# A change to a kernel

A Trainium2 kernel in Tile for eight cores. Each change is traced through the code before it is run; then its result is given, and at the end why.

## The inputs

From the reference program:

~~~python
kernel_name = 'mk_seq_preln_d1_jaxref_r8_52768e'
~~~

The reference program's inputs, by name, type and shape, before any split over the cores:

~~~text
L0_attn_x: bfloat16 [2, 1024, 128]
L0_attn_Wq: bfloat16 [128, 128]
L0_attn_bq: bfloat16 [128]
L0_attn_Wk: bfloat16 [128, 128]
L0_attn_bk: bfloat16 [128]
L0_attn_Wv: bfloat16 [128, 128]
L0_attn_bv: bfloat16 [128]
L0_attn_Wp: bfloat16 [128, 128]
L0_attn_bp: bfloat16 [128]
L0_attn_rel_bias_table: bfloat16 [32, 16]
L0_ffn_Wr: bfloat16 [128, 8]
L0_ffn_norm_w: bfloat16 [8, 128]
L0_ffn_Wg: bfloat16 [8, 128, 256]
L0_ffn_Wu: bfloat16 [8, 128, 256]
L0_ffn_Wd: bfloat16 [8, 256, 128]
L0_ffn_f_norm: bfloat16 [128]
L0_ffn_fWg: bfloat16 [128, 64]
L0_ffn_fWu: bfloat16 [128, 64]
L0_ffn_fWd: bfloat16 [64, 128]
~~~

## The kernel

This version passes the check below. Parts that the changes do not touch are left out, as marked.

~~~python
import math
import ml_dtypes
import numpy as np
import concourse.bass as bass
from concourse import mybir
from concourse.kernels.custom_comms.mesh import tile_mesh_einops_device
F32 = mybir.dt.float32
FR = mybir.dt.float32r
BF = mybir.dt.bfloat16
AF = mybir.ActivationFunctionType
OP = mybir.AluOpType
GROUPS = [list(range(8))]
SCALE = 1.0 / math.sqrt(8.0)
NEAR = 240
QK2_MAX = (66.0 / SCALE) ** 2
TABLE_MAX = 6.0 / (2 * SCALE)
def input_shard_spec():
    cols = ("core_b", "hbm")
    return {
        "L0_attn_x": ("core_a", None, None),
        "L0_attn_Wq": (None, cols),
        "L0_attn_Wk": (None, cols),
        "L0_attn_Wv": (None, cols),
        "L0_attn_bq": (cols,),
        "L0_attn_bk": (cols,),
        "L0_attn_rel_bias_table": (None, cols),
    }
def _bucket(n):
    n = np.maximum(n, 0)
    ns = np.maximum(n, 1).astype(np.float32)
    big = 16 + (np.log(ns / np.float32(16)) / np.float32(math.log(8.0)) * np.float32(16)).astype(np.int32)
    return np.where(n < 16, n, np.minimum(big, 31))
# ... lines 33 to 41 left out
    eye = np.eye(128, dtype=np.float32)
# ... lines 43 to 59 left out
def kernel(tc, ins, outs):
    with tc.manual_schedule():
        _body(tc, ins, outs)
def _body(tc, ins, outs):
# ... lines 64 to 71 left out
    scr = nc.dram_tensor("toep", [4, 128 + NEAR], BF, kind="Internal")
    scr2 = nc.dram_tensor("toep_full", [4, 2047], BF, kind="Internal")
    A = lambda n: ins["L0_attn_" + n]
    M = lambda n: ins["L0_ffn_" + n]
    x = A("x")
    out = outs[0]
    V, S, G, T = nc.vector, nc.scalar, nc.gpsimd, nc.tensor
    AX = mybir.AxisListType.X
# ... lines 80 to 87 left out
    ):
        xn_ = [wk.tile([128, 4, 128], BF, name=f"x{v}") for v in range(2)]
        xsrc = lambda v: x[0, 512 * v:512 * v + 512, :].rearrange("(j p) c -> p j c", p=128)
        ident = cp.tile([128, 128], BF, name="ident")
        w = cp.tile([128, 96], BF, name="w")
        taug = cp.tile([33, 4], BF, name="taug")
        t31 = cp.tile([1, 4], BF, name="t31")
        oh = cp.tile([33, 128 + NEAR], BF, name="oh")
        bqk = cp.tile([128, 64], BF, name="bqk")
        cs = cp.tile([128, 8, 16], F32, name="cs")
        c2 = cp.tile([128, 768], BF, name="c2")
        rev_t = cp.tile([128, 128], BF, name="rev_t")
# ... lines 100 to 109 left out
        G.dma_start(out=taug[0:32, :], in_=A("rel_bias_table")[:, :])
        nc.sync.dma_start(out=cs[:], in_=c_cs[:, :, :])
        G.dma_start(out=t31[:], in_=A("rel_bias_table")[31:32, :])
# ... lines 113 to 115 left out
        avg = cp.tile([128, 128], BF, name="avg")
        V.memset(avg[:], 1.0 / 128)
        warm = cp.tile([1, 1], F32, name="warm")
        V.memset(warm[:], 0.0)
        S.preload_act_table_set("natural_log_exp_and_others")
        S.activation(out=warm[:], in_=warm[:], func=AF.Exp)
        ones = cp.tile([1, 128], BF, name="ones")
        V.memset(ones[:], 1.0)
        mones = cp.tile([1, 128], BF, name="mones")
        V.memset(mones[:], -1.0)
        Qn = wk.tile([128, 8, 4, 32], BF, name="Qn")
        Kn = wk.tile([128, 8, 4, 32], BF, name="Kn")
        V.memset(Qn[:].rearrange("p j a c -> p (j a) c")[:, :, 24:32], 0.0)
        V.memset(Kn[:].rearrange("p j a c -> p (j a) c")[:, :, 24:32], 0.0)
        Vx = cp.tile([128, 8, 4, 36], FR, name="Vx")
        pwe3 = cp.tile([128, 3], F32, name="pwe3")
        G.memset(pwe3[:, 0:2], -0.5)
        G.memset(pwe3[:, 2:3], 0.5)
        ebase = cp.tile([128, 8], F32, name="ebase")
# ... lines 135 to 137 left out
        G.memset(bass.AP(tensor=v0.tensor, offset=v0.offset + 32, ap=[v0.ap[0], [144, 8], [37, 4]]), 1.0)
        vfr = Vx[:]
        wc = wk.tile([128, 96], F32, name="wc")
        whl = cp.tile([128, 2, 96], BF, name="whl")
        def centre():
            wm = pms.tile([128, 96], F32, name="wm", tag="ms")
            T.matmul(wm[:], lhsT=avg[:], rhs=w[:], start=True, stop=True)
            V.tensor_tensor(out=wc[:], in0=w[:], in1=wm[:], op=OP.subtract)
            V.tensor_copy(out=whl[:, 0, :], in_=wc[:])
            V.tensor_tensor(out=whl[:, 1, :], in0=wc[:], in1=whl[:, 0, :], op=OP.subtract)
        QT = cp.tile([128, 1024], BF, name="QT")
        KT = cp.tile([128, 1024], BF, name="KT")
        xT = wk.tile([128, 8, 128], BF, name="xT")
        L = [dict(), dict()]
        def ln_stats(v, js=range(4)):
            d = L[v]
            if "st" not in d:
                d["st"] = wk.tile([128, 4, 6], F32, name=f"st{v}")
            for j in js:
                V.bn_stats(out=d["st"][:, j, :], in_=xn_[v][:, j, :])
        def ln_rstd(v):
            d = L[v]
            st = d["st"]
            dm = wk.tile([128, 4], F32, name=f"dm{v}")
            sv = wk.tile([128, 4], F32, name=f"sv{v}")
            rs = wk.tile([128, 4], F32, name=f"rs{v}")
            V.tensor_tensor(out=dm[:], in0=st[:, :, 1], in1=st[:, :, 4], op=OP.subtract)
            V.tensor_tensor(out=sv[:], in0=st[:, :, 2], in1=st[:, :, 5], op=OP.add)
            V.tensor_tensor(out=dm[:], in0=dm[:], in1=dm[:], op=OP.mult)
            V.tensor_scalar(out=sv[:], in0=sv[:], scalar1=1.0 / 128, scalar2=1e-5, op0=OP.mult, op1=OP.add)
            V.scalar_tensor_tensor(out=sv[:], in0=dm[:], scalar=0.25, in1=sv[:], op0=OP.mult, op1=OP.add)
            lv = wk.tile([128, 4], F32, name=f"lv{v}")
            S.activation(out=lv[:], in_=sv[:], func=AF.Ln)
            S.activation(out=rs[:], in_=lv[:], func=AF.Exp, scale=-0.5)
            d["rs"] = rs
        def ln_xT(v, eng):
            xps = psc.tile([128, 4, 128], BF, name=f"xps{v}", tag="sc")
            for j in range(4):
                T.transpose(out=xps[:, j, :], in_=xn_[v][:, j, :], identity=ident[:])
            if eng is S:
                S.copy(out=xT[:, 4 * v:4 * v + 4, :], in_=xps[:])
            else:
                V.tensor_copy(out=xT[:, 4 * v:4 * v + 4, :], in_=xps[:])
        def ln_proj(v):
            pj = (pms if v else psc).tile([128, 4, 128], F32, name=f"pj{v}", tag="ms" if v else "sc")
            pqk = pj[:].rearrange("p j c -> p (j c)")[:, 0:256].rearrange("p (j c) -> p j c", c=64)
            pv_ = pj[:].rearrange("p j c -> p (j c)")[:, 256:384].rearrange("p (j c) -> p j c", c=32)
            for j in range(4):
                for s_ in range(2):
                    T.matmul(pqk[:, j, :], lhsT=xT[:, 4 * v + j, :], rhs=whl[:, s_, 0:64], start=s_ == 0 and j == 0, stop=False)
                    T.matmul(pv_[:, j, :], lhsT=xT[:, 4 * v + j, :], rhs=whl[:, s_, 64:96], start=False, stop=s_ == 1 and j == 3)
            L[v]["pqk"], L[v]["pv"] = pqk, pv_
        def rope_bias(v, eng, eng0=None):
            J0 = 4 * v
            csv = cs[:, J0:J0 + 4, :]
            tb = lambda lo, hi: csv[:, :, lo:hi].unsqueeze(2).to_broadcast([128, 4, 8, hi - lo])
            bc = wk.tile([128, 4, 8, 8], F32, name=f"bc{v}")
            bt = wk.tile([128, 4, 8, 8], F32, name=f"bt{v}")
            bv_ = bqk[:].rearrange("p (h d) -> p h d", d=8).unsqueeze(1)
            (eng0 or eng).tensor_tensor(out=bc[:], in0=bv_.to_broadcast([128, 4, 8, 8]), in1=tb(0, 8), op=OP.mult)
            eng.tensor_tensor(out=bt[:, :, :, 0:4], in0=bv_[:, :, :, 4:8].to_broadcast([128, 4, 8, 4]), in1=tb(8, 12), op=OP.mult)
            eng.tensor_tensor(out=bt[:, :, :, 4:8], in0=bv_[:, :, :, 0:4].to_broadcast([128, 4, 8, 4]), in1=tb(12, 16), op=OP.mult)
            eng.tensor_tensor(out=bc[:], in0=bc[:], in1=bt[:], op=OP.add)
            L[v]["bc"] = bc
        def rope(v):
            d = L[v]
            pqk, rs = d["pqk"], d["rs"]
            csr = wk.tile([128, 4, 16], F32, name=f"csr{v}")
            V.tensor_tensor(out=csr[:], in0=cs[:, 4 * v:4 * v + 4, :], in1=rs[:].unsqueeze(2).to_broadcast([128, 4, 16]), op=OP.mult)
            tb = lambda lo, hi: csr[:, :, lo:hi].unsqueeze(2).to_broadcast([128, 4, 8, hi - lo])
            q4 = pqk.rearrange("p j (h d) -> p j h d", d=8)
            m1 = wk.tile([128, 4, 8, 8], F32, name=f"m1{v}")
            m2 = wk.tile([128, 4, 8, 8], F32, name=f"m2{v}")
            V.tensor_tensor(out=m1[:], in0=q4, in1=tb(0, 8), op=OP.mult)
            V.tensor_tensor(out=m2[:, :, :, 0:4], in0=q4[:, :, :, 4:8], in1=tb(8, 12), op=OP.mult)
            V.tensor_tensor(out=m2[:, :, :, 4:8], in0=q4[:, :, :, 0:4], in1=tb(12, 16), op=OP.mult)
            V.tensor_tensor(out=m1[:], in0=m1[:], in1=m2[:], op=OP.add)
            d["m1"] = m1
        def rope_end(v):
            d = L[v]
            m1 = d["m1"]
            rp = wk.tile([128, 2, 4, 32], F32, name=f"rp{v}")
            V.tensor_tensor(
                out=rp[:].rearrange("p q j c -> p j q c"),
                in0=m1[:].rearrange("p j (q a) d -> p j q (a d)", q=2),
                in1=d["bc"][:].rearrange("p j (q a) d -> p j q (a d)", q=2), op=OP.add)
            d["rp"] = rp
        def v_evac(v):
            V.tensor_tensor(
                out=bass.AP(tensor=vfr.tensor, offset=vfr.offset + 576 * v, ap=[vfr.ap[0], [144, 4], [44, 4], [1, 8]]),
                in0=L[v]["pv"].rearrange("p j (a d) -> p j a d", d=8),
                in1=L[v]["rs"][:].unsqueeze(2).unsqueeze(3).to_broadcast([128, 4, 4, 8]), op=OP.mult)
        def hilo(v, qc, kc, mid=None):
            J0 = 4 * v
            rp = L[v]["rp"]
            q_r = rp[:, 0].rearrange("p j (a d) -> p (j a) d", d=8)
            k_r = rp[:, 1].rearrange("p j (a d) -> p (j a) d", d=8)
            qv = Qn[:, J0:J0 + 4].rearrange("p j a (s d) -> p (j a) s d", d=8)
            kv = Kn[:, J0:J0 + 4].rearrange("p j a (s d) -> p (j a) s d", d=8)
            kc(out=kv[:, :, 0:2, :], in_=k_r.unsqueeze(2).to_broadcast([128, 16, 2, 8]))
            qc(out=qv[:, :, 0:3:2, :], in_=q_r.unsqueeze(2).to_broadcast([128, 16, 2, 8]))
            v_evac(v)
            if mid:
                mid()
            V.tensor_tensor(out=qv[:, :, 1, :], in0=q_r, in1=qv[:, :, 0, :], op=OP.subtract)
            V.tensor_tensor(out=kv[:, :, 2, :], in0=k_r, in1=kv[:, :, 0, :], op=OP.subtract)
        def qkT0(mid):
            qps = psc.tile([128, 4, 128], BF, name="qps", tag="sc")
            kps = psc.tile([128, 4, 128], BF, name="kps", tag="sc")
            for j in range(4):
                T.transpose(out=qps[:, j, :], in_=Qn[:, j].rearrange("p a c -> p (a c)"), identity=ident[:])
            for j in range(4):
                T.transpose(out=kps[:, j, :], in_=Kn[:, j].rearrange("p a c -> p (a c)"), identity=ident[:])
            V.tensor_copy(out=QT[:, 0:512], in_=qps[:].rearrange("p j t -> p (j t)"))
            S.copy(out=KT[:, 0:512], in_=kps[:].rearrange("p j t -> p (j t)"))
            mid()
        qkb = []
        def qT1():
            both = pms.tile([128, 2, 4, 128], BF, name="qk_ps", tag="ms")
            qkb.append(both)
            for j in range(4):
                T.transpose(out=both[:, 0, j, :], in_=Qn[:, 4 + j].rearrange("p a c -> p (a c)"), identity=ident[:])
            V.tensor_copy(out=QT[:, 512:1024], in_=both[:, 0].rearrange("p j t -> p (j t)"))
        def kT1():
            both = qkb[0]
            for j in range(4):
                T.transpose(out=both[:, 1, j, :], in_=Kn[:, 4 + j].rearrange("p a c -> p (a c)"), identity=ident[:])
            V.tensor_copy(out=KT[:, 512:1024], in_=both[:, 1].rearrange("p j t -> p (j t)"))
        hank = wk.tile([128, 4, NEAR], BF, name="hank")
        EB = cp.tile([128, 4, NEAR], F32, name="EB")
        fsbt = []
        def toeplitz():
            fps = ppv.tile([4, 128 + NEAR], F32, name="fps", tag="pv")
            T.matmul(fps[:], lhsT=taug[:], rhs=oh[:], start=True, stop=True)
            fsb = wk.tile([4, 128 + NEAR], BF, name="fsb")
            fsbt.append(fsb)
            S.copy(out=fsb[:], in_=fps[:])
            nc.sync.dma_start(out=scr[:, :], in_=fsb[:])
            sa = scr[:, :]
            nc.sync.dma_start(out=hank[:], in_=bass.AP(tensor=sa.tensor, offset=0, ap=[[1, 128], [128 + NEAR, 4], [1, NEAR]]))
        epst = [None, None]
        def near_factor(h, step):
            if step == 0:
                eps_ = ppv.tile([128, 2, NEAR], F32, name=f"eps{h}", tag="pv")
                epst[h] = eps_
                T.matmul(eps_[:], lhsT=rev, rhs=hank[:, 2 * h:2 * h + 2, :], start=True, stop=False)
                T.matmul(eps_[:], lhsT=mones[:], rhs=t31[:, 2 * h:2 * h + 2].unsqueeze(2).to_broadcast([1, 2, NEAR]), start=False, stop=True)
            else:
                S.activation(out=EB[:, 2 * h:2 * h + 2, :], in_=epst[h][:], func=AF.Exp, scale=SCALE)
        def spin(n):
            d = psc.tile([128, 2, 512], F32, name=f"spin{len(spins)}", tag="sc")
            spins.append(d)
            for _ in range(n):
                T.matmul(d[:, 0, 0:128], lhsT=ident[:], rhs=ident[:], start=True, stop=True)
        spins = []
        ln_stats(0)
        ln_rstd(0)
        ln_xT(0, S)
        toeplitz()
        spin(4)
        centre()
        spin(6)
        rope_bias(0, G, V)
        ln_stats(1, [0])
        ln_proj(0)
        ln_xT(1, S)
        spin(4)
        ln_proj(1)
        rope(0)
        rope_end(0)
        spin(14)
        hilo(0, S.copy, G.tensor_copy, mid=lambda: ln_stats(1, [1]))
        ln_stats(1, [2, 3])
        rope_bias(1, G)
        qkT0(lambda: ln_rstd(1))
        pid = nc.sync.partition_id()
        eye = cp.tile([128, 128], F32, name="eye")
        wp = cp.tile([128, 128], BF, name="wp")
        bvb = cp.tile([128, 1], BF, name="bvb")
        bpr = cp.tile([1, 128], BF, name="bpr")
        xs = wk.tile([128, 8, 32], BF, name="xs")
        nc.sync.dma_start(out=c2[:], in_=c_2[:, 128:896])
        nc.sync.dma_start(out=xs[:], in_=x[0, :, :].rearrange("(i p) c -> p i c", p=128)[:, :, bass.ds((pid % 4) * 32, 32)])
        nc.sync.dma_start(out=eye[:], in_=c_eye[:, :])
        nc.sync.dma_start(out=wp[:], in_=A("Wp")[:, :])
        nc.sync.dma_start(out=bvb[:], in_=A("bv")[:].unsqueeze(1))
        nc.sync.dma_start(out=bpr[:], in_=A("bp")[:].unsqueeze(0))
        wr_b = cp.tile([128, 8], BF, name="wr_b")
        nc.sync.dma_start(out=wr_b[:], in_=M("Wr")[:, :])
        nwt = cp.tile([128, 9], BF, name="nwt")
        nc.sync.dma_start(out=nwt[:, 0:8], in_=M("norm_w")[:, :].rearrange("e c -> c e"))
        nc.sync.dma_start(out=nwt[:, 8:9], in_=M("f_norm")[:].unsqueeze(1))
        wgu_r = wk.tile([128, 8, 2, 256], BF, name="wgu_r")
        fgu_r = wk.tile([128, 2, 64], BF, name="fgu_r")
        wd = cp.tile([128, 8, 2, 128], BF, name="wd")
        fwd = cp.tile([64, 128], BF, name="fwd")
# ... lines 334 to 339 left out
        smask = cp.tile([128, 8], F32, name="smask")
        nc.sync.dma_start(out=smask[:], in_=c_sm[bass.ds(pid, 1), :].to_broadcast([128, 8]))
        wgu = cp.tile([128, 8, 2, 256], BF, name="wgu")
        fgu = cp.tile([128, 2, 64], BF, name="fgu")
        nwf = cp.tile([128, 9], F32, name="nwf")
        wr = cp.tile([128, 8], F32, name="wr")
        xrc = wk.tile([128, 2, 128], F32, name="xrc")
        xrx = wk.tile([128, 8, 32], BF, name="xrx")
        ohb = wk.tile([128, 2, 8], BF, name="ohb")
        bvm = wk.tile([128, 128], BF, name="bvm")
        def x_exchange():
            tile_mesh_einops_device(tc, xrx[:], xs[:], rearrange="R (t S) i c -> S (i t) R c", replica_groups=GROUPS)
        def small_consts():
            G.tensor_copy(out=bvm[:], in_=bvb[:].to_broadcast([128, 128]))
            G.tensor_copy(out=wr[:], in_=wr_b[:])
            G.tensor_copy(out=nwf[:], in_=nwt[:])
        def scale_w(e):
            V.tensor_scalar(out=wgu[:, e], in0=wgu_r[:, e], scalar1=nwf[:, e:e + 1], scalar2=None, op0=OP.mult)
            if e == 7:
                V.tensor_scalar(out=fgu[:], in0=fgu_r[:], scalar1=nwf[:, 8:9], scalar2=None, op0=OP.mult)
        def residual():
            rr = pms.tile([128, 2, 128], F32, name="rr", tag="ms")
            for v in range(2):
                T.matmul(rr[:, v, :], lhsT=bvm[:], rhs=wp[:], start=True, stop=False)
                T.matmul(rr[:, v, :], lhsT=ones[:], rhs=bpr[:], start=False, stop=False)
                for b in range(2):
                    T.matmul(rr[:, v, :], lhsT=sel(v, b), rhs=xrx[:, 4 * b:4 * b + 4, :].rearrange("p r c -> p (r c)"), start=False, stop=b == 1)
            V.tensor_copy(out=xrc[:], in_=rr[:])
# ... lines 368 to 384 left out
        def scores(m):
            if m >= len(pairs):
                return
            d = pairs[m]
            for pr in range(2):
                d["s"][pr] = psc.tile([128, 2, 512], F32, name=f"s{d['nm']}_{pr}", tag="sc")
            nI = len(d["items"])
            for k, (J, qs, wdt, off) in enumerate(d["items"]):
                for a in range(4):
                    T.matmul(d["s"][a // 2][:, a % 2, off:off + wdt], lhsT=KT[32 * a:32 * a + 32, 128 * J:128 * J + 128],
                             rhs=QT[32 * a:32 * a + 32, qs:qs + wdt], start=k == 0, stop=k == nI - 1, tile_position=(32 * a, 0))
        def expo(m, pr):
            d = pairs[m]
            P = pp.tile([128, 2, 512], FR, name=f"P{d['nm']}_{pr}", tag="P")
            d["P"][pr] = P
            S.activation(out=P[:, :, 0:d["tot"]], in_=d["s"][pr][:, :, 0:d["tot"]], func=AF.Exp, scale=SCALE)
        def near(m, pr, eng):
            d = pairs[m]
            for (J, qs, wdt, off) in d["items"]:
                u0 = qs - 128 * J
                nw = min(NEAR - u0, wdt)
                if nw > 0:
                    sl = d["P"][pr][:, :, off:off + nw]
                    eng.tensor_tensor(out=sl, in0=sl.bitcast(F32), in1=EB[:, 2 * pr:2 * pr + 2, u0:u0 + nw], op=OP.mult)
        def pvmm(m, prs=(0, 1)):
            if m < 0:
                return
            d = pairs[m]
            if d["first"] and 0 in prs:
                pvt[d["v"]] = ppv.tile([36, 512], F32, name=f"pv{d['v']}", tag="pv")
            pv = pvt[d["v"]]
            c0 = d["c0"]
            for pr in prs:
                for k, (J, qs, wdt, off) in enumerate(d["items"]):
                    for i in range(2):
                        T.matmul(pv[:, qs - c0:qs - c0 + wdt], lhsT=Vx[:, J, 2 * pr + i, :], rhs=d["P"][pr][:, i, off:off + wdt],
                                 start=d["first"] and pr == 0 and i == 0 and k == 0, stop=d["last"] and pr == 1 and i == 1 and k == len(d["items"]) - 1)
        yrt = [None, None]
        ysbt = [None, None]
        def y_evac(v):
            pv = pvt[v]
            ysb = wk.tile([36, 512], F32, name=f"ysb{v}")
            ysbt[v] = ysb
            V.tensor_copy(out=ysb[:, 0:256], in_=pv[:, 0:256])
            if v:
                S.copy(out=ysb[:, 256:512], in_=pv[:, 256:512])
            else:
                V.tensor_copy(out=ysb[:, 256:512], in_=pv[:, 256:512])
        def y_out(v):
            ysb = ysbt[v]
            yt = pms.tile([128, 4, 36], F32, name=f"yt{v}", tag="ms")
            for i in range(4):
                T.transpose(out=yt[:, i, :], in_=ysb[:, 128 * i:128 * i + 128], identity=eye[0:36, 0:36])
            rec = wk.tile([128, 4, 4], F32, name=f"rec{v}")
            V.reciprocal(out=rec[:], in_=yt[:, :, 32:36])
            yn = wk.tile([128, 4, 32], F32, name=f"yn{v}")
            V.tensor_tensor(
                out=yn[:].rearrange("p i (a d) -> p i a d", d=8), in0=yt[:, :, 0:32].rearrange("p i (a d) -> p i a d", d=8),
                in1=rec[:].unsqueeze(3).to_broadcast([128, 4, 4, 8]), op=OP.mult)
            V.copy_predicated(out=yn[:].rearrange("p i c -> p (i c)"), mask=bad[:].to_broadcast([128, 128]),
                              data=yfb[:, 4 * v:4 * v + 4, :].rearrange("p i c -> p (i c)"))
            yr = wk.tile([64, 8, 32], F32, name=f"yr{v}")
            tile_mesh_einops_device(tc, yr[:], yn[:], rearrange="R (t S) i c -> S (i t) R c", replica_groups=GROUPS)
            yrt[v] = yr
        mx = wk.tile([128, 2, 2], F32, name="mx")
        m3 = wk.tile([128, 3], F32, name="m3")
        G.memset(m3[:], 0.0)
        bad = wk.tile([128, 1], mybir.dt.int32, name="bad")
        yfb = cp.tile([128, 8, 32], F32, name="yfb")
        G.memset(yfb[:], 0.0)
        def guard_sq(v):
            sq = wk.tile([128, 256], F32, name=f"sq{v}")
            rpf = L[v]["rp"][:].rearrange("p q j c -> p (q j c)")
            G.tensor_tensor(out=sq[:], in0=rpf, in1=rpf, op=OP.mult)
            L[v]["sq"] = sq
        def guard_max(v):
            n2 = wk.tile([128, 32], F32, name=f"n2{v}")
            V.reduce_sum(out=n2[:], in_=L[v]["sq"][:].rearrange("p (n d) -> p n d", d=8), axis=AX)
            V.reduce_max(out=mx[:, v, :], in_=n2[:].rearrange("p (q n) -> p q n", q=2), axis=AX)
        def guard_all():
            V.tensor_tensor(out=m3[:, 0:2], in0=mx[:, 0, :], in1=mx[:, 1, :], op=OP.max)
            V.tensor_reduce(out=m3[0:32, 2:3], in_=taug[0:32, :], axis=AX, op=OP.max, apply_absolute_value=True)
            mt = pms.tile([3, 128], F32, name="mt", tag="ms")
            T.transpose(out=mt[:], in_=m3[:], identity=eye[:])
            m1_ = wk.tile([3, 1], F32, name="m1_")
            V.reduce_max(out=m1_[:], in_=mt[:], axis=AX)
            L[0]["m1_"] = m1_
        def guard_flag():
            mb = pms.tile([128, 3], F32, name="mb", tag="ms")
            T.matmul(mb[:], lhsT=L[0]["m1_"][:].to_broadcast([3, 128]), rhs=eye[0:3, 0:3], start=True, stop=True)
            fl = wk.tile([128, 4], F32, name="fl")
            V.tensor_copy(out=fl[:, 0:3], in_=mb[:])
            V.tensor_scalar(out=fl[:, 3:4], in0=fl[:, 0:1], scalar1=fl[:, 1:2], scalar2=QK2_MAX, op0=OP.mult, op1=OP.is_le)
            V.tensor_scalar(out=fl[:, 2:3], in0=fl[:, 2:3], scalar1=TABLE_MAX, scalar2=fl[:, 3:4], op0=OP.is_le, op1=OP.mult)
            V.tensor_scalar(out=bad[:], in0=fl[:, 2:3], scalar1=0.5, scalar2=None, op0=OP.is_lt)
        def exact_attention():
            fS = psc.tile([128, 2, 512], F32, name="fS", tag="sc")
            fM = pms.tile([128, 4, 128], F32, name="fM", tag="ms")
            flag = nc.values_load(bad[0:1, 0:1], skip_runtime_bounds_check_because="only compared with 1")
            with tc.If(flag == 1):
                n0 = 1023 - 127
                frow = wk.tile([4, 2047], BF, name="frow")
                G.memset(frow[:, 0:n0], -1e30)
                V.tensor_copy(out=frow[:, n0:n0 + 128 + NEAR], in_=fsbt[0][:])
                V.tensor_copy(out=frow[:, n0 + 128 + NEAR:], in_=fsbt[0][:, 127 + NEAR:128 + NEAR].to_broadcast([4, 2047 - n0 - 128 - NEAR]))
                nc.sync.dma_start(out=scr2[:, :], in_=frow[:])
                BH = wk.tile([128, 4, 1920], BF, name="BH")
                sa = scr2[:, :]
                nc.sync.dma_start(out=BH[:], in_=bass.AP(tensor=sa.tensor, offset=0, ap=[[1, 128], [2047, 4], [1, 1920]]))
                m = wk.tile([128, 2], F32, name="fm")
                P = wk.tile([128, 1024], F32, name="fP")
                PT = wk.tile([128, 4, 128], FR, name="fPT")
                QB = wk.tile([128, 128], BF, name="QB")
                hm = wk.tile([128, 4], F32, name="hm")
                G.memset(hm[:], 0.0)
                for a in range(4):
                    G.memset(hm[32 * a:32 * a + 32, a:a + 1], 1.0)
                Sf = fS[:].rearrange("p b c -> p (b c)")
                with tc.For_i(0, 8) as I:
                    for a in range(4):
                        V.tensor_scalar(out=QB[:], in0=QT[:, bass.ds(I * 128, 128)], scalar1=hm[:, a:a + 1], scalar2=None, op0=OP.mult)
                        for c in (0, 512):
                            r0, r1 = 1023 - c, 511 - c
                            T.matmul(Sf[:, c:c + 512], lhsT=QB[:], rhs=KT[:, r0:r1 if r1 >= 0 else None:-1], start=True, stop=False)
                            T.matmul(Sf[:, c:c + 512], lhsT=ident[:], rhs=BH[:, a, bass.ds(I * 128 + c, 512)], start=False, stop=True)
                        V.reduce_max(out=m[:, 0:1], in_=Sf, axis=AX)
                        V.tensor_scalar(out=m[:, 1:2], in0=m[:, 0:1], scalar1=-SCALE, scalar2=None, op0=OP.mult)
                        S.activation(out=P[:], in_=Sf[:, ::-1], func=AF.Exp, scale=SCALE, bias=m[:, 1:2])
                        for g in (0, 4):
                            for j in range(g, g + 4):
                                T.transpose(out=fM[:, j - g, :], in_=P[:, 128 * j:128 * j + 128], identity=eye[:])
                            V.tensor_copy(out=PT[:], in_=fM[:])
                            for j in range(g, g + 4):
                                T.matmul(fS[:, 0, 0:36], lhsT=PT[:, j - g, :], rhs=Vx[:, j, a, :], start=j == 0, stop=j == 7)
                        V.reciprocal(out=m[:, 0:1], in_=fS[:, 0, 32 + a:33 + a])
                        V.tensor_scalar(out=yfb[:].rearrange("p i c -> p (i c)")[:, bass.ds(I * 32 + 8 * a, 8)],
                                        in0=fS[:, 0, 8 * a:8 * a + 8], scalar1=m[:, 0:1], scalar2=None, op0=OP.mult)
        R = [dict(), dict()]
        def route_units(v):
            d = R[v]
            def u0():
                yr = yrt[v]
                yp = pms.tile([128, 2, 64], F32, name=f"yp{v}", tag="ms")
                for b in range(2):
                    T.transpose(out=yp[:, b, :], in_=yr[:, 4 * b:4 * b + 4, :].rearrange("p r c -> p (r c)"), identity=eye[0:64, 0:64])
                d["yp"] = yp
            def u1():
                yh = wk.tile([128, 128], BF, name=f"yh{v}")
                yl = wk.tile([128, 128], BF, name=f"yl{v}")
                ypf = d["yp"][:].rearrange("p b t -> p (b t)")
                if v:
                    S.copy(out=yh[:], in_=ypf)
                else:
                    V.tensor_copy(out=yh[:], in_=ypf)
                V.tensor_tensor(out=yl[:], in0=ypf, in1=yh[:], op=OP.subtract)
                d["yh"], d["yl"] = yh, yl
            def u2():
                z = pms.tile([128, 128], F32, name=f"z{v}", tag="ms")
                T.matmul(z[:], lhsT=d["yh"][:], rhs=wp[:], start=True, stop=False)
                T.matmul(z[:], lhsT=d["yl"][:], rhs=wp[:], start=False, stop=True)
                d["z"] = z
            def u3():
                act = v == 0
                x2 = wk.tile([128, 128], F32, name=f"x2_{v}")
                V.tensor_tensor(out=x2[:], in0=d["z"][:], in1=xrc[:, v, :], op=OP.add)
                st = wk.tile([128, 6], F32, name=f"st2_{v}")
                mv = wk.tile([128, 2], F32, name=f"mv{v}")
                V.bn_stats(out=st[:], in_=x2[:])
                V.bn_aggr(out=mv[:], in_=st[:])
                va = wk.tile([128, 3], F32, name=f"va{v}")
                V.tensor_scalar(out=va[:, 0:3:2], in0=mv[:, 1:2].to_broadcast([128, 2]), scalar1=1.0 + 1e-6, scalar2=1e-11, op0=OP.mult, op1=OP.add)
                pw = wk.tile([128, 3], F32, name=f"pw{v}")
                if not act:
                    G.tensor_tensor(out=pw[:, 0:1], in0=va[:, 0:1], in1=pwe3[:, 0:1], op=OP.pow)
                V.tensor_scalar(out=va[:, 1:2], in0=mv[:, 1:2], scalar1=1e-5, scalar2=None, op0=OP.add)
                if not act:
                    G.tensor_tensor(out=pw[:, 1:3], in0=va[:, 1:3], in1=pwe3[:, 1:3], op=OP.pow)
                d["va"] = va
                d.update(x2=x2, mv=mv, pw=pw)
            def u3b():
                va, pw = d["va"], d["pw"]
                lv2 = wk.tile([128, 2], F32, name=f"lv2{v}")
                S.activation(out=lv2[:], in_=va[:, 0:2], func=AF.Ln)
                S.activation(out=pw[:, 0:2], in_=lv2[:], func=AF.Exp, scale=-0.5)
                S.activation(out=pw[:, 2:3], in_=lv2[:, 0:1], func=AF.Exp, scale=0.5)
            def u4():
                h = wk.tile([128, 128], F32, name=f"h{v}")
                V.tensor_scalar(out=h[:], in0=d["x2"][:], scalar1=d["mv"][:, 0:1], scalar2=d["pw"][:, 0:1], op0=OP.subtract, op1=OP.mult)
                hp = pms.tile([128, 128], F32, name=f"hp{v}", tag="ms")
                T.transpose(out=hp[:], in_=h[:], identity=eye[:])
                d["hp"] = hp
            def u5():
                hTf = wk.tile([128, 128], F32, name=f"hTf{v}")
                hTb = wk.tile([128, 128], BF, name=f"hTb{v}")
                V.tensor_copy(out=hTb[:], in_=d["hp"][:])
                if v:
                    S.copy(out=hTf[:], in_=d["hp"][:])
                else:
                    V.tensor_copy(out=hTf[:], in_=d["hp"][:])
                d["hTb"], d["hTf"] = hTb, hTf
            def u6():
                lp = pms.tile([128, 8], F32, name=f"lp{v}", tag="ms")
                T.matmul(lp[:], lhsT=d["hTf"][:], rhs=wr[:], start=True, stop=True)
                d["lp"] = lp
            def u7():
                pw = d["pw"]
                lg = wk.tile([128, 8], F32, name=f"lg{v}")
                V.tensor_scalar(out=lg[:], in0=d["lp"][:], scalar1=pw[:, 1:2], scalar2=pw[:, 2:3], op0=OP.mult, op1=OP.mult)
                m8 = wk.tile([128, 8], F32, name=f"m8{v}")
                V.max(out=m8[:], in_=lg[:])
                lm = wk.tile([128, 8], F32, name=f"lm{v}")
                V.tensor_scalar(out=lm[:], in0=lg[:], scalar1=m8[:, 0:1], scalar2=None, op0=OP.subtract)
                ex = wk.tile([128, 8], F32, name=f"ex{v}")
# ... lines 598 to 600 left out
                ohf = wk.tile([128, 8], F32, name=f"ohf{v}")
# ... lines 602 to 604 left out
            def u7b():
                S.activation(out=d["ex"][:], in_=d["lm"][:], func=AF.Exp)
            def u8():
                xn = wk.tile([128, 128], F32, name=f"xn{v}")
                G.tensor_scalar(out=xn[:], in0=d["x2"][:], scalar1=d["mv"][:, 0:1], scalar2=d["pw"][:, 1:2], op0=OP.subtract, op1=OP.mult)
                base = wk.tile([128, 128], F32, name=f"base{v}")
                G.tensor_tensor(out=base[:], in0=d["x2"][:], in1=xn[:], op=OP.add)
                d.update(xn=xn, base=base)
            def u9():
                sm = wk.tile([128, 2], F32, name=f"sm{v}")
                V.reduce_sum(out=sm[:, 0:1], in_=d["ex"][:], axis=AX)
                V.reciprocal(out=sm[:, 1:2], in_=sm[:, 0:1])
                wt = wk.tile([128, 8], F32, name=f"wt{v}")
                V.scalar_tensor_tensor(out=wt[:], in0=d["ex"][:], scalar=sm[:, 1:2], in1=d["ohf"][:], op0=OP.mult, op1=OP.mult)
                sw = wk.tile([128, 1], F32, name=f"sw{v}")
                V.reduce_sum(out=sw[:], in_=wt[:], axis=AX)
                accp = wk.tile([128, 128], F32, name=f"accp{v}")
                G.tensor_scalar(out=accp[:], in0=d["xn"][:], scalar1=sw[:], scalar2=None, op0=OP.mult)
                acc = wk.tile([128, 128], F32, name=f"acc{v}")
                d.update(wt=wt, acc=acc, accp=accp)
            return [u0, u1, u2, u3, u4, u5, u6, u7, u8, u9, u3b, u7b]
        def e_up(v, g):
            d = R[v]
            if g == 4:
                gu = ppv.tile([128, 2, 256], F32, name=f"gu{v}_{g}", tag="pv")
# ... lines 630 to 633 left out
            gu = psc.tile([128, 2, 512], F32, name=f"gu{v}_{g}", tag="sc")
# ... lines 635 to 639 left out
        def e_act(v, g):
            d = R[v]
            gu = d["gu", g]
            pr, wd_ = (64, 128) if g == 4 else (128, 512)
            ga = ap_.tile([pr, wd_], BF, name=f"ga{v}_{g}", tag="ga")
            S.activation(out=ga[:], in_=gu[0:pr, 0, 0:wd_], func=AF.Gelu)
            d["ga", g] = ga
        def e_mul(v, g):
            d = R[v]
            gu = d["gu", g]
            pr, wd_ = (64, 128) if g == 4 else (128, 512)
            at = ap_.tile([pr, wd_], BF, name=f"at{v}_{g}", tag="at")
            src = gu[0:64, 0, 128:256] if g == 4 else gu[:, 1, :]
            V.tensor_tensor(out=at[:], in0=d["ga", g][:], in1=src, op=OP.mult)
            d["at", g] = at
        def e_dn(v, g):
            d = R[v]
            at = d["at", g]
            if g == 4:
                T.matmul(d["gu", 4][:, 1, 0:128], lhsT=at[:], rhs=fwd[:], start=True, stop=True)
                return
            D = d["gu", g][:, 0, 0:256].rearrange("p (i c) -> p i c", i=2)
            d["D", g] = D
            for i in range(2):
                for f in range(2):
                    T.matmul(D[:, i, :], lhsT=at[:, 256 * i + 128 * f:256 * i + 128 * f + 128], rhs=wd[:, 2 * g + i, f, :], start=f == 0, stop=f == 1)
        def e_acc(v, g):
            d = R[v]
            if g == 4:
                fo = wk.tile([128, 128], F32, name=f"fo{v}")
# ... lines 670 to 675 left out
            for i in range(2):
                e = 2 * g + i
                D = d["D", g][:, i, :]
                if i == 1 and g < 3:
                    t = ap_.tile([128, 128], F32, name=f"t{v}_{g}", tag="t")
                    S.activation(out=t[:], in_=D, func=AF.Copy, scale=wt[:, e:e + 1])
                    G.tensor_tensor(out=d["accp"][:], in0=d["accp"][:], in1=t[:], op=OP.add)
                elif e == 0:
                    V.tensor_scalar(out=acc[:], in0=D, scalar1=wt[:, e:e + 1], scalar2=None, op0=OP.mult)
                else:
                    V.scalar_tensor_tensor(out=acc[:], in0=D, scalar=wt[:, e:e + 1], in1=acc[:], op0=OP.mult, op1=OP.add)
        gat = wk.tile([128, 8, 16], BF, name="gat")
        def count_gather():
            tile_mesh_einops_device(tc, gat[:], ohb[:].rearrange("p v e -> p (v e)"), repeat="R p c -> S p R c", replica_groups=GROUPS)
        def positions():
            gs = wk.tile([128, 16], BF, name="gs")
            gl = wk.tile([128, 16], BF, name="gl")
            gmk = wk.tile([128, 8, 16], F32, name="gmk")
            with nc.allow_low_precision(reason="counts up to 8 are exact in bf16"):
                V.reduce_sum(out=gs[:], in_=gat[:].rearrange("p r c -> p c r"), axis=AX)
                G.tensor_tensor(out=gmk[:], in0=gat[:], in1=smask[:].unsqueeze(2).to_broadcast([128, 8, 16]), op=OP.mult)
                V.reduce_sum(out=gl[:], in_=gmk[:].rearrange("p r c -> p c r"), axis=AX)
            pos = pms.tile([128, 2, 8], F32, name="pos", tag="ms")
            for v in range(2):
                T.matmul(pos[:, v, :], lhsT=(lstr, a_le)[v], rhs=gs[:, 0:8], start=True, stop=False)
                T.matmul(pos[:, v, :], lhsT=(a_lt, lstr)[v], rhs=gs[:, 8:16], start=False, stop=False)
                T.matmul(pos[:, v, :], lhsT=ident[:], rhs=gl[:, 8 * v:8 * v + 8], start=False, stop=True)
            ov = wk.tile([128, 2, 2], F32, name="ov")
            dr = wk.tile([128, 2, 8], F32, name="dr")
            for v in range(2):
                V.scalar_tensor_tensor(out=dr[:, v, :], in0=pos[:, v, :], scalar=512.0, in1=R[v]["ohf"][:], op0=OP.is_ge, op1=OP.mult)
            V.reduce_max(out=ov[:, 0, :], in_=dr[:], axis=AX)
            V.tensor_scalar(out=ov[:, 1, :], in0=ov[:, 0, :], scalar1=-1.0, scalar2=1.0, op0=OP.mult, op1=OP.add)
            for v in range(2):
                R[v]["ov"], R[v]["nov"] = ov[:, 0, v:v + 1], ov[:, 1, v:v + 1]
        def fin_base(v):
            d = R[v]
            fb = wk.tile([128, 128], F32, name=f"fb{v}")
            G.tensor_scalar(out=fb[:], in0=d["fo"][:], scalar1=d["ov"], scalar2=None, op0=OP.mult)
            G.tensor_tensor(out=fb[:], in0=fb[:], in1=d["base"][:], op=OP.add)
            d["fb"] = fb
        def final(v):
            d = R[v]
            res = wk.tile([128, 128], BF, name=f"res{v}")
            V.scalar_tensor_tensor(out=res[:], in0=d["acc"][:], scalar=d["nov"], in1=d["fb"][:], op0=OP.mult, op1=OP.add)
            ev = wk.tile([128, 8, 128], BF, name=f"ev{v}")
            tile_mesh_einops_device(tc, ev[:], res[:], repeat="R p c -> S p R c", replica_groups=GROUPS)
            for b in range(2):
                nc.sync.dma_start(out=out[b, 512 * v:512 * v + 512, :].rearrange("(k r) c -> k r c", r=8), in_=ev[64 * b:64 * b + 64])
        r0, r1 = route_units(0), route_units(1)
        NP = len(pairs)
        scores(0)
        expo(0, 0)
        x_exchange()
        rope(1)
        guard_sq(0)
        rope_end(1)
        near_factor(0, 0)
        expo(0, 1)
        scores(1)
        near_factor(0, 1)
        near_factor(1, 0)
        hilo(1, V.tensor_copy, G.tensor_copy)
        expo(1, 0)
        near_factor(1, 1)
        qT1()
        kT1()
        expo(1, 1)
        scores(2)
        guard_sq(1)
        small_consts()
        near(0, 0, V)
        near(0, 1, G)
        near(1, 0, V)
        near(1, 1, G)
        guard_max(0)
        expo(2, 0)
        scores(3)
        pvmm(0)
        expo(2, 1)
        near(2, 0, V)
        near(2, 1, G)
        guard_max(1)
        expo(3, 0)
        scores(4)
        pvmm(1)
        guard_all()
        expo(3, 1)
        near(3, 0, V)
        near(3, 1, G)
        expo(4, 0)
        scores(5)
        pvmm(2)
        y_evac(0)
        guard_flag()
        expo(4, 1)
        near(4, 0, V)
        near(4, 1, G)
        expo(5, 0)
        scores(6)
        residual()
        pvmm(3)
        expo(5, 1)
        near(5, 0, V)
        near(5, 1, G)
        exact_attention()
        y_out(0)
        scale_w(0)
        expo(6, 0)
        scores(7)
        pvmm(4)
        expo(6, 1)
        near(6, 0, V)
        near(6, 1, G)
        scale_w(1)
        scale_w(2)
        expo(7, 0)
        scores(8)
        pvmm(5)
        r0[0]()
        r0[1]()
        expo(7, 1)
        scale_w(3)
        expo(8, 0)
        scores(9)
        r0[2]()
        pvmm(6)
        r0[3]()
        pvmm(7)
        scale_w(4)
        expo(8, 1)
        r0[10]()
        r0[4]()
        r0[5]()
        scale_w(5)
        expo(9, 0)
        pvmm(8)
        expo(9, 1)
        scale_w(6)
        scale_w(7)
        pvmm(NP - 1)
        y_evac(1)
        r0[6]()
        r0[7]()
        r0[11]()
        y_out(1)
        e_up(0, 0)
        wrm2 = cp.tile([1, 1], F32, name="wrm2")
        S.activation(out=wrm2[:], in_=warm[:], func=AF.Gelu)
        e_up(0, 1)
        e_act(0, 0)
        e_act(0, 1)
        r0[8]()
        e_mul(0, 0)
        e_up(0, 4)
        e_act(0, 4)
        e_dn(0, 0)
        r0[9]()
        e_mul(0, 1)
        r1[0]()
        r1[1]()
        r1[2]()
        e_up(0, 2)
        e_act(0, 2)
        e_acc(0, 0)
        r1[3]()
        e_dn(0, 1)
        e_mul(0, 4)
        e_dn(0, 4)
        r1[4]()
        r1[5]()
        e_up(1, 0)
        r1[6]()
        e_act(1, 0)
        e_acc(0, 1)
        e_mul(0, 2)
        r1[7]()
        count_gather()
        e_acc(0, 4)
# ... lines 855 to 892 left out
~~~

## The check

Each version is built for the chip and then run in the instruction-level simulator with its race detector on. The run must end, and the outputs must be finite and agree with the reference within bounds. A version can fail by a data race, a semaphore race, a deadlock, NaN or inf, wrong values, a read of memory that it has not written, or a refusal by the build. The simulator fills memory that was never written with NaN and refuses most reads of bytes that still belong to an earlier tile. Tile gives a tile its slot at its first write; tiles of one tag take their slots in the order in which the code first writes them, while other ready work may be reordered; a deadlock over slots is found when the kernel is built.

## Change 1, to the kernel above

~~~diff
--- before.py
+++ after.py
@@ -186,7 +186,7 @@
                 for s_ in range(2):
                     T.matmul(pqk[:, j, :], lhsT=xT[:, 4 * v + j, :], rhs=whl[:, s_, 0:64], start=s_ == 0 and j == 0, stop=False)
                     T.matmul(pv_[:, j, :], lhsT=xT[:, 4 * v + j, :], rhs=whl[:, s_, 64:96], start=False, stop=s_ == 1 and j == 3)
-            L[v]["pqk"], L[v]["pv"] = pqk, pv_
+            L[v]["pqk"], L[v]["pv"], L[v]["pj"] = pqk, pv_, pj
         def rope_bias(v, eng, eng0=None):
             J0 = 4 * v
             csv = cs[:, J0:J0 + 4, :]
@@ -289,6 +289,9 @@
             spins.append(d)
             for _ in range(n):
                 T.matmul(d[:, 0, 0:128], lhsT=ident[:], rhs=ident[:], start=True, stop=True)
+        def spin_pj(n):
+            for _ in range(n):
+                T.matmul(L[1]["pj"][:, 3, :], lhsT=ident[:], rhs=ident[:], start=True, stop=True)
         spins = []
         ln_stats(0)
         ln_rstd(0)
@@ -305,7 +308,7 @@
         ln_proj(1)
         rope(0)
         rope_end(0)
-        spin(14)
+        spin(10)
         hilo(0, S.copy, G.tensor_copy, mid=lambda: ln_stats(1, [1]))
         ln_stats(1, [2, 3])
         rope_bias(1, G)
@@ -441,17 +444,18 @@
             V.tensor_tensor(
                 out=yn[:].rearrange("p i (a d) -> p i a d", d=8), in0=yt[:, :, 0:32].rearrange("p i (a d) -> p i a d", d=8),
                 in1=rec[:].unsqueeze(3).to_broadcast([128, 4, 4, 8]), op=OP.mult)
-            V.copy_predicated(out=yn[:].rearrange("p i c -> p (i c)"), mask=bad[:].to_broadcast([128, 128]),
-                              data=yfb[:, 4 * v:4 * v + 4, :].rearrange("p i c -> p (i c)"))
+            V.copy_predicated(out=yfb[v].rearrange("p i c -> p (i c)"), mask=ok[:].to_broadcast([128, 128]), data=yn[:].rearrange("p i c -> p (i c)"))
+            yn = yfb[v]
             yr = wk.tile([64, 8, 32], F32, name=f"yr{v}")
-            tile_mesh_einops_device(tc, yr[:], yn[:], rearrange="R (t S) i c -> S (i t) R c", replica_groups=GROUPS)
+            tile_mesh_einops_device(tc, yr[:], yn, rearrange="R (t S) i c -> S (i t) R c", replica_groups=GROUPS)
             yrt[v] = yr
         mx = wk.tile([128, 2, 2], F32, name="mx")
         m3 = wk.tile([128, 3], F32, name="m3")
         G.memset(m3[:], 0.0)
-        bad = wk.tile([128, 1], mybir.dt.int32, name="bad")
-        yfb = cp.tile([128, 8, 32], F32, name="yfb")
-        G.memset(yfb[:], 0.0)
+        ok = wk.tile([128, 1], mybir.dt.int32, name="ok")
+        yfb_all = cp.tile([128, 8, 32], F32, name="yfb")
+        yfb = [yfb_all[:, 4 * v:4 * v + 4, :] for v in range(2)]
+        G.memset(yfb_all[:], 0.0)
         def guard_sq(v):
             sq = wk.tile([128, 256], F32, name=f"sq{v}")
             rpf = L[v]["rp"][:].rearrange("p q j c -> p (q j c)")
@@ -461,27 +465,32 @@
             n2 = wk.tile([128, 32], F32, name=f"n2{v}")
             V.reduce_sum(out=n2[:], in_=L[v]["sq"][:].rearrange("p (n d) -> p n d", d=8), axis=AX)
             V.reduce_max(out=mx[:, v, :], in_=n2[:].rearrange("p (q n) -> p q n", q=2), axis=AX)
-        def guard_all():
-            V.tensor_tensor(out=m3[:, 0:2], in0=mx[:, 0, :], in1=mx[:, 1, :], op=OP.max)
-            V.tensor_reduce(out=m3[0:32, 2:3], in_=taug[0:32, :], axis=AX, op=OP.max, apply_absolute_value=True)
+        def guard_all(step):
+            if step == 0:
+                V.tensor_tensor(out=m3[:, 0:2], in0=mx[:, 0, :], in1=mx[:, 1, :], op=OP.max)
+                V.tensor_reduce(out=m3[0:32, 2:3], in_=taug[0:32, :], axis=AX, op=OP.max, apply_absolute_value=True)
+                return
             mt = pms.tile([3, 128], F32, name="mt", tag="ms")
             T.transpose(out=mt[:], in_=m3[:], identity=eye[:])
             m1_ = wk.tile([3, 1], F32, name="m1_")
             V.reduce_max(out=m1_[:], in_=mt[:], axis=AX)
             L[0]["m1_"] = m1_
-        def guard_flag():
-            mb = pms.tile([128, 3], F32, name="mb", tag="ms")
-            T.matmul(mb[:], lhsT=L[0]["m1_"][:].to_broadcast([3, 128]), rhs=eye[0:3, 0:3], start=True, stop=True)
+        def guard_flag(step):
+            if step == 0:
+                mb = pms.tile([128, 3], F32, name="mb", tag="ms")
+                T.matmul(mb[:], lhsT=L[0]["m1_"][:].to_broadcast([3, 128]), rhs=eye[0:3, 0:3], start=True, stop=True)
+                L[0]["mb"] = mb
+                return
+            mb = L[0]["mb"]
             fl = wk.tile([128, 4], F32, name="fl")
             V.tensor_copy(out=fl[:, 0:3], in_=mb[:])
             V.tensor_scalar(out=fl[:, 3:4], in0=fl[:, 0:1], scalar1=fl[:, 1:2], scalar2=QK2_MAX, op0=OP.mult, op1=OP.is_le)
-            V.tensor_scalar(out=fl[:, 2:3], in0=fl[:, 2:3], scalar1=TABLE_MAX, scalar2=fl[:, 3:4], op0=OP.is_le, op1=OP.mult)
-            V.tensor_scalar(out=bad[:], in0=fl[:, 2:3], scalar1=0.5, scalar2=None, op0=OP.is_lt)
+            V.tensor_scalar(out=ok[:], in0=fl[:, 2:3], scalar1=TABLE_MAX, scalar2=fl[:, 3:4], op0=OP.is_le, op1=OP.mult)
         def exact_attention():
             fS = psc.tile([128, 2, 512], F32, name="fS", tag="sc")
             fM = pms.tile([128, 4, 128], F32, name="fM", tag="ms")
-            flag = nc.values_load(bad[0:1, 0:1], skip_runtime_bounds_check_because="only compared with 1")
-            with tc.If(flag == 1):
+            flag = nc.values_load(ok[0:1, 0:1], skip_runtime_bounds_check_because="only compared with 0")
+            with tc.If(flag == 0):
                 n0 = 1023 - 127
                 frow = wk.tile([4, 2047], BF, name="frow")
                 G.memset(frow[:, 0:n0], -1e30)
@@ -517,7 +526,7 @@
                             for j in range(g, g + 4):
                                 T.matmul(fS[:, 0, 0:36], lhsT=PT[:, j - g, :], rhs=Vx[:, j, a, :], start=j == 0, stop=j == 7)
                         V.reciprocal(out=m[:, 0:1], in_=fS[:, 0, 32 + a:33 + a])
-                        V.tensor_scalar(out=yfb[:].rearrange("p i c -> p (i c)")[:, bass.ds(I * 32 + 8 * a, 8)],
+                        V.tensor_scalar(out=yfb_all[:].rearrange("p i c -> p (i c)")[:, bass.ds(I * 32 + 8 * a, 8)],
                                         in0=fS[:, 0, 8 * a:8 * a + 8], scalar1=m[:, 0:1], scalar2=None, op0=OP.mult)
         R = [dict(), dict()]
         def route_units(v):
@@ -724,6 +733,7 @@
                 nc.sync.dma_start(out=out[b, 512 * v:512 * v + 512, :].rearrange("(k r) c -> k r c", r=8), in_=ev[64 * b:64 * b + 64])
         r0, r1 = route_units(0), route_units(1)
         NP = len(pairs)
+        spin(8)
         scores(0)
         expo(0, 0)
         x_exchange()
@@ -733,33 +743,37 @@
         near_factor(0, 0)
         expo(0, 1)
         scores(1)
+        spin_pj(12)
         near_factor(0, 1)
         near_factor(1, 0)
         hilo(1, V.tensor_copy, G.tensor_copy)
         expo(1, 0)
         near_factor(1, 1)
+        scores(2)
         qT1()
+        guard_sq(1)
+        guard_max(0)
         kT1()
         expo(1, 1)
-        scores(2)
-        guard_sq(1)
+        guard_max(1)
         small_consts()
         near(0, 0, V)
         near(0, 1, G)
+        guard_all(0)
         near(1, 0, V)
         near(1, 1, G)
-        guard_max(0)
         expo(2, 0)
         scores(3)
+        guard_all(1)
         pvmm(0)
+        guard_flag(0)
         expo(2, 1)
         near(2, 0, V)
         near(2, 1, G)
-        guard_max(1)
+        guard_flag(1)
         expo(3, 0)
         scores(4)
         pvmm(1)
-        guard_all()
         expo(3, 1)
         near(3, 0, V)
         near(3, 1, G)
@@ -767,49 +781,48 @@
         scores(5)
         pvmm(2)
         y_evac(0)
-        guard_flag()
+        exact_attention()
         expo(4, 1)
         near(4, 0, V)
         near(4, 1, G)
         expo(5, 0)
         scores(6)
-        residual()
+        y_out(0)
         pvmm(3)
         expo(5, 1)
         near(5, 0, V)
         near(5, 1, G)
-        exact_attention()
-        y_out(0)
         scale_w(0)
         expo(6, 0)
         scores(7)
+        residual()
         pvmm(4)
         expo(6, 1)
         near(6, 0, V)
         near(6, 1, G)
         scale_w(1)
-        scale_w(2)
         expo(7, 0)
         scores(8)
+        r0[0]()
         pvmm(5)
-        r0[0]()
         r0[1]()
+        scale_w(2)
         expo(7, 1)
+        pvmm(6)
         scale_w(3)
         expo(8, 0)
         scores(9)
         r0[2]()
-        pvmm(6)
         r0[3]()
         pvmm(7)
-        scale_w(4)
         expo(8, 1)
         r0[10]()
         r0[4]()
         r0[5]()
+        scale_w(4)
+        pvmm(8)
+        expo(9, 0)
         scale_w(5)
-        expo(9, 0)
-        pvmm(8)
         expo(9, 1)
         scale_w(6)
         scale_w(7)
~~~

### Trace

1. Hunks in diff order.
 - `ln_proj` also stores the PSUM tile `pj` in `L[v]`.
 - `spin_pj(n)` is new. It writes columns 384..511 of `pj1` (tag "ms") from `ident`.
 - `spin(14)` becomes `spin(10)`, with the same "sc" tile.
 - `y_out` copies `yn` into `yfb[v]` under mask `ok`, and the mesh sends `yfb[v]`.
 - `bad` becomes `ok`; `yfb` becomes `yfb_all` plus two views.
 - `guard_all` and `guard_flag` are split into two steps ("ms" tiles `mt`, `mb`).
 - The `If` tests `flag == 0`.
 - `spin(8)` is added before `scores(0)`.
 - `scores(2)`, the guards, `exact_attention`, `y_out(0)`, `residual`, `pvmm(6)`, `pvmm(8)` and several `scale_w` and `r0` units move.

2. `spin_pj`. `pj` is [128,4,128] F32, which is 2048 bytes, one bank. `pqk` is columns 0..255 and `pv_` is 256..383, so `[:, 3, :]` is 384..511 and no live data is overwritten. Does `start=True` harm `pv_`, which `v_evac(1)` reads later inside `hilo(1)`? The Trainium skill's PSUM page says the flag clears the written bits of the bank, not the data. Both accumulations ended in `ln_proj(1)`, so nothing adds there again. `rope(1)` reads `pqk` before, and Tile orders same-bank pairs. The values survive.

3. `ok`. `fl[:,3:4]` is 1.0 or 0.0; `ok` = (`fl2 <= TABLE_MAX`) * `fl3`, so int32 1 when safe. Safe: `copy_predicated` puts `yn` into `yfb[v]`. Unsafe: the values computed in the `If` stay, which is the old choice reversed. `yfb_all` is set to zero by `G.memset` first. `yfb[v]` is already an AP of shape [128,4,32]; `.rearrange` and passing `yn` without `[:]` fit that. The rebinding of `yn` follows its last use as a tile. The two halves are disjoint, so `y_out(1)` does not touch bytes that the first exchange sends. Closed.

4. Guards. `guard_sq(1)` follows `rope_end(1)`. `guard_max(0)` and `guard_max(1)` precede `guard_all(0)`, so both halves of `mx` are written. `guard_all(1)` writes `mt` and `m1_`; `guard_flag(0)` reads `m1_`; `guard_flag(1)` reads `mb` and writes `ok`, ahead of `exact_attention`. Every name is written first.

5. `scores(2)` before `qT1`. Does pair 2 read QT columns 512..1023? The table `pairs` is left out. `y_evac(0)` comes straight after `pvmm(2)`, so pairs 0 to 2 cover v=0. The causal block widths 512, 384 and 256+128 make three pairs, and the seven others make NP=10, matching `scores(9)`. Pair 2 needs only columns 0..511, written in `qkT0`.

6. Slots per PSUM tag. The pool lines are left out, but the printed code limits them. An "sc" tile [128,2,512] F32 is 4 KiB per partition, two banks; "ms" and "pv" tiles take one bank each; there are 8 banks. "sc" therefore has at most 3 slots, as "ms" and "pv" need one each. Are there only 2? In the tail, `e_up(0, 0)`, `e_up(0, 1)` and `e_up(0, 2)` all come before `e_acc(0, 0)`, which reads `gu0_0`. `e_act(0, 2)` on ScalarE precedes the ScalarE copy inside `e_acc(0, 0)`. With 2 slots, `gu0_2` would wait for a ScalarE instruction queued behind one that needs `gu0_2`. In written order the passing code therefore needs 3, with one bank each for "ms" and "pv".

7. "sc" tiles in the moved order, 3 slots.
 - `spin(8)`: `qps` and `kps` are live at most, so it fits.
 - `scores(0)`: two tiles, after `qps` and `kps` are copied out.
 - `scores(1)` follows `expo(0, 1)`: it fits.
 - `scores(2)` follows `expo(1, 0)`: live `s1_1`, `s2_0`, `s2_1`, exactly 3.
 - `scores(3)`, `scores(4)` and `scores(5)` repeat this. After `scores(5)`: `s4_1`, `s5_0`, `s5_1`.

8. `exact_attention` now follows `pvmm(2)` and `y_evac(0)`, and stands before `expo(4, 1)`. Its `fS` is an "sc" tile, first written by `T.matmul(Sf[:, c:c + 512], ...)` inside `tc.If(flag == 0)`. Is a slot free? The three are held by `s4_1`, whose only reader `expo(4, 1)` is the next line after the block, and by `s5_0`, `s5_1`, read by `expo(5, *)` later still. None is free.

9. The same count in the old order: `exact_attention` stood after `expo(5, 1)`, with `scores(6)` issued. Live were `s6_0` and `s6_1`, and the third slot had been freed by `expo(5, 1)`. The old position fitted; the new one is a reader short.

10. Can `expo(4, 1)` go first? The block holds ScalarE work, `S.activation(out=P[:], in_=Sf[:, ::-1], ...)`, which depends on the matmuls into `fS`. Tile schedules an `If` as one unit, and nothing outside can be interleaved with its inside. So with the block ahead of `expo(4, 1)` on ScalarE, the matmul waits for `s4_1`, its release waits for `expo(4, 1)`, and that waits behind the block. The cycle stands whether or not the branch is taken, because slots are assigned at build. The escape is that the scheduler takes `expo(4, 1)`, which does not depend on the block, before the block. The whole body is under `tc.manual_schedule()`, which speaks for the written order, though the printed lines do not settle it.

11. "ms" with one slot: `mt`, then `mb` (released by `guard_flag(1)`), `fM`, `yt0`, `rr`, `yp0`. Each is read out before the next is written. "pv": `pv0` is read out by `y_evac(0)` before `pvmm(3)` allocates `pv1`. No fault.

12. Remaining moves. `residual` still precedes `r0[3]`, which reads `xrc`. `pvmm(6)` follows `expo(6, 1)` and `near(6, *)`; `pvmm(8)` follows `expo(8, 1)`. All `scale_w` calls precede `e_up(0, 0)`. `y_out(0)` follows `ok`, `yfb_all` and `y_evac(0)`. These hold.

13. Weighing. Values, masks and first writes close. One fault is left: `fS` asks for a fourth "sc" slot before the reader of `s4_1`, across an indivisible block. It would be met at build, before any value exists. The forecast is a deadlock over slots, with a pass possible only if `expo(4, 1)` is scheduled ahead of the block.

Verdict before the run: it deadlocks (chance of passing: 30 in 100).

### Result

The version deadlocked.

~~~text
concourse.bass_interp.DeadlockException: Deadlock detected!
Tile fS_551 (needed by I-560, BassTileConditionalBlock from kernel.py::493) is waiting for a slot of tag 'sc' of pool 'psc' (bufs=3); all of that tag's slots are held by s1_5_1_515, s1_6_0_530, s1_6_1_531.
If the tiles on a line above must be live at the same time, raise bufs= for their tag or give some of them another tag.
Core 0, ins I-703, InstActivation from kernel.py::403 deadlocked waiting for instruction I-560, BassTileConditionalBlock from kernel.py::493 to start in instruction I-703
Core 0, ins I-704, InstTensorTensor from kernel.py::411 deadlocked waiting for instruction I-560, BassTileConditionalBlock from kernel.py::493 to start in instruction I-704
Core 0, ins I-705, InstTensorTensor from kernel.py::411 deadlocked waiting for instruction I-703, InstActivation from kernel.py::403 to complete in instruction I-705
Core 0, ins I-705, InstTensorTensor from kernel.py::411 deadlocked waiting for instruction I-560, BassTileConditionalBlock from kernel.py::493 to start in instruction I-705
Core 0, ins I-707, InstActivation from kernel.py::403 deadlocked waiting for instruction I-703, InstActivation from kernel.py::403 to start in instruction I-707
Core 0, ins I-710, InstMatmult from kernel.py::397 deadlocked waiting for instruction I-591, InstMatmult from kernel.py::517 to start in instruction I-710
Core 0, ins I-710, InstMatmult from kernel.py::397 deadlocked waiting for instruction I-560, BassTileConditionalBlock from kernel.py::493 to start in instruction I-710
Core 0, ins I-711, InstMatmult from kernel.py::397 deadlocked waiting for instruction I-591, InstMatmult from kernel.py::517 to start in instruction I-711
Core 0, ins I-711, InstMatmult from kernel.py::397 deadlocked waiting for instruction I-710, InstMatmult from kernel.py::397 to start in instruction I-711
Core 0, ins I-712, InstMatmult from kernel.py::397 deadlocked waiting for
~~~

## Trying a fix

Steps 8 and 10 found it: `fS_551` for I-560 finds the three 'sc' slots held by `s1_5_1_515`, `s1_6_0_530` and `s1_6_1_531`, while I-703, likely `expo(4, 1)`, waits for I-560 to start. The repair puts that reader ahead of the block.

~~~diff
--- before.py
+++ after.py
@@ -782,6 +782,6 @@
         pvmm(2)
         y_evac(0)
+        expo(4, 1)
         exact_attention()
-        expo(4, 1)
         near(4, 0, V)
         near(4, 1, G)
~~~

`expo(4, 1)` releases `s4_1`, so `fS` is the third live "sc" tile beside `s5_0` and `s5_1`. `scores(6)` then takes the slots of `fS` and of `s5_0`, released by the block and by `expo(5, 0)`. `y_out(0)` still follows the block. "ms" passes from `mb` to `fM` to `yt0`. What remains is a fault that the build hid: the exchange from a view of `yfb_all`, or the writes of `spin_pj`. Both look sound, so a pass is likely. Chance of passing: 86 in 100.

The patched version passed the check.

The run confirms that, with `expo(4, 1)` ahead of the block, the build finds a slot for `fS`, and that the rest of the change passes; the patched version was not run on a chip. The patch cures the fault for the check. It gives up one line of the change's order: the block now follows `expo(4, 1)`. The old place after `expo(5, 1)` would also leave a slot, but later than the change wants.

## Why change 1 failed

A conditional block needs a slot for its tile before it starts, and under `tc.manual_schedule()` later work on its engines waits for that start. Under it, a reader placed behind the block on one of those engines therefore cannot free the slot that the block needs. The two waits come from the message.

In the passing kernel the call stood after `expo(5, 1)`, with only pair 6's two tiles live, so a third slot was free.

On a chip. The build stops while the instructions are being ordered, so no program exists and nothing reaches a chip.

The trace in hindsight. The forecast was right, and steps 8 to 10 decided it. Step 6's inference of 3 slots is confirmed by bufs=3, though the pool line is left out. The message prints `s1_5_1` where step 8 wrote `s4_1`: the printed name is `s{d['nm']}_{pr}`, and `nm` is in left-out lines, so step 5's count of three pairs for the first half rests on inference. Step 10 left open whether `expo(4, 1)` could be scheduled first; the message shows that it was not, and the guess that `tc.manual_schedule()` speaks for the written order agrees with this. The patched version passed once that one call was written ahead of the block, which also bears out steps 11 and 12: the check found no second fault.

To carry over. When a conditional block that first writes a tile is moved, or work is moved across it, count the slots of that tile's tag that are live where the block stands, and check that enough holders have their last reader before the block, or on an engine that does not wait for it, to leave a slot free.
